# A change to a kernel

A Trainium2 kernel in raw Bass. Each change is traced through the code before it is run; then its result is given, and at the end why.

## The inputs

From the reference program:

~~~python
kernel_name = 'mk_adj_ffn_d2_adj_r2_067f51'
~~~

The reference program's inputs, by name, type and shape:

~~~text
x: float32 [2048, 256]
adj: float32 [2048, 2048]
L0_gnn_W_sa: float32 [256, 256]
L0_gnn_a_sa: float32 [1, 512]
L0_gnn_W_gcnb: float32 [256, 256]
L0_gnn_b_gcnb: float32 [256]
L0_gnn_Wa: float32 [1, 512]
L0_gnn_ba: float32 [1]
L0_gnn_Wb: float32 [1, 512]
L0_gnn_bb: float32 [1]
L0_ffn_gate_w: float32 [256, 8]
L0_ffn_gate_b: float32 [8]
L0_ffn_w1: float32 [8, 256, 1024]
L0_ffn_b1: float32 [8, 1024]
L0_ffn_w2: float32 [8, 1024, 256]
L0_ffn_b2: float32 [8, 256]
L1_gnn_W: float32 [4, 64, 64]
L1_gnn_V: float32 [4, 2, 64, 1]
L1_gnn_enc_bn_gamma: float32 [256]
L1_gnn_enc_bn_beta: float32 [256]
L1_gnn_enc_mlp_W: float32 [256, 256]
L1_gnn_enc_mlp_b: float32 [256]
L1_gnn_enc_mlp_bn_gamma: float32 [256]
L1_gnn_enc_mlp_bn_beta: float32 [256]
L1_gnn_dec_mlp_W: float32 [256, 256]
L1_gnn_dec_mlp_b: float32 [256]
L1_gnn_dec_mlp_bn_gamma: float32 [256]
L1_gnn_dec_mlp_bn_beta: float32 [256]
L1_ffn_Wg: float32 [256, 8]
L1_ffn_bg: float32 [8]
L1_ffn_W1: float32 [8, 256, 1024]
L1_ffn_b1: float32 [8, 1024]
L1_ffn_W2: float32 [8, 1024, 256]
L1_ffn_b2: float32 [8, 256]
~~~

## The kernel

This version passes the check below. Parts that the changes do not touch are left out, as marked.

~~~python
from contextlib import ExitStack
import concourse.bass as bass
from concourse import mybir
F32 = mybir.dt.float32
BF16 = mybir.dt.bfloat16
F32R = mybir.dt.float32r
I32 = mybir.dt.int32
U32 = mybir.dt.uint32
ALU = mybir.AluOpType
ACT = mybir.ActivationFunctionType
AX_X = mybir.AxisListType.X
P = 128
N = 2048
NT = N // P
D = 256
KC = D // P
E = 8
# ... lines 18 to 20 left out
BLK = 256
BT = BLK // P
NB = (TOP * N + E * (BLK - 1)) // BLK
H = 4
DH = D // H
LN_EPS = 1e-5
BN_EPS = 1e-6
ds = bass.ds
VEC_NAMES = ["L1_gnn_enc_bn_gamma", "L1_gnn_enc_bn_beta", "L1_gnn_enc_mlp_b", "L1_gnn_enc_mlp_bn_gamma",
             "L1_gnn_enc_mlp_bn_beta", "L1_gnn_dec_mlp_b", "L1_gnn_dec_mlp_bn_gamma", "L1_gnn_dec_mlp_bn_beta"]
VEC_COL = {name: 8 + KC * i for i, name in enumerate(VEC_NAMES)}
# ... lines 32 to 36 left out
        self.eng, self.sem, self.count = eng, sem, 0
    def did(self, ins):
        ins.then_inc(self.sem, 1)
        self.count += 1
    def settle(self):
        self.eng.wait_ge(self.sem, self.count)
    def link(self, ins):
        self.did(ins)
        self.settle()
# ... lines 46 to 50 left out
def layer_norm_vector(k, dve, chain, var_ready, std_ready, tile_ready, x_ready=None):
# ... lines 52 to 85 left out
def phase_load(k, I):
    nc = k.nc
    RING = 4
    with ExitStack() as ctx:
# ... lines 90 to 94 left out
        ps_adj = ctx.enter_context(nc.psum_tensor("ps_adj", [P, 4, 512], F32))
# ... lines 96 to 102 left out
        dve_done, var_ready, std_ready = k.sem("dve_done_a"), k.sem("var_a"), k.sem("std_a")
# ... lines 104 to 106 left out
        rows = [("L0_gnn_Wa", 0, 4), ("L0_gnn_Wb", 4, 4)] + [(n, VEC_COL[n], KC) for n in VEC_NAMES]
# ... lines 108 to 122 left out
            def _(sp):
                for q in range(4):
                    sp.dma_start(k.x[:, 4 * q:4 * q + 4, :], xv[:, 4 * q:4 * q + 4, :]).then_inc(x_in[q], 16)
                def load(i, u, first):
                    if not first:
                        sp.wait_ge(adj_ps, (i - RING + 1) * GR)
                    sp.dma_start(adj_rows[:, u, :], I["adj"][ds(i * P, P), :]).then_inc(adj_in[u], 16)
                for u in range(RING):
                    load(u, u, True)
                with sp.Fori(1, NT // RING) as g:
                    for u in range(RING):
                        load(g * RING + u, u, False)
                sp.wait_ge(b1_sb, 2)
                sp.dma_start(k.b1_dram, b1_cols[:]).then_inc(b1_out, 16)
                sp.wait_ge(b1_out, 16)
# ... lines 138 to 203 left out
            def _(dve):
                chain = Chain(dve, dve_done)
                layer_norm_vector(k, dve, chain, var_ready, std_ready, tile_ready, x_in)
                with dve.Fori(0, NT) as i:
                    for g in (1, 3):
                        dve.wait_ge(adj_ps, i * GR + g + 1)
                        nc.vector.tensor_copy(k.adjT[:, 4 * g:4 * g + 4, ds(i * P, P)],
                                              ps_adj[:, g, :].rearrange("p (j t) -> p j t", j=4)).then_inc(adj_sb_dve, 1)
def rows_of(I, name, count):
    src = I[name]
# ... lines 214 to 216 left out
def phase_gnn0(k, I):
    nc = k.nc
    HALF = NT // 2
    HW_ = HALF * P
    W = D + 2
    RING = 4
    with ExitStack() as ctx:
        def sb(name, shape, dt=F32):
            return ctx.enter_context(nc.sbuf_tensor(name, shape, dt))
# ... lines 226 to 241 left out
        inv = sb("inv", [P, HALF])
        dve_done, act_done = k.sem("dve_done_b"), k.sem("act_done_b")
        vec_ready, proj_ps, proj_sb = k.sem("vec_ready"), k.sem("proj_ps"), k.sem("proj_sb")
        left_ps, left_sb = k.sem("left_ps"), k.sem("left_sb")
        z_ready, leaky_ready, exp_ready = k.sem("z_ready"), k.sem("leaky_ready"), k.sem("exp_ready")
        edge_ready, edge_used = k.sem("edge_ready"), k.sem("edge_used")
# ... lines 248 to 250 left out
        with ExitStack() as pctx, nc.Block() as block:
            ps_h = pctx.enter_context(nc.psum_tensor("ps_h", [P, 2, 512], F32))
            ps_s = pctx.enter_context(nc.psum_tensor("ps_s", [P, 2, 512], F32))
            ps_left = pctx.enter_context(nc.psum_tensor("ps_left", [P, 4, 512], F32))
# ... lines 255 to 289 left out
            def _(pe):
                pe.wait_ge(vec_ready, 1)
                for n in range(NT):
                    if n >= 2:
                        pe.wait_ge(proj_sb, n - 1)
                    for c in range(KC):
                        nc.tensor.matmul(ps_h[:, n % 2, :], k.xnT[:, c, n * P:(n + 1) * P], k.w_cat[:, c, :],
                                         start=(c == 0), stop=(c == KC - 1))
                    for c in range(KC):
                        ins = nc.tensor.matmul(ps_s[:, n % 2, 0:6], k.xnT[:, c, n * P:(n + 1) * P], vec6[:, c, :],
                                               start=(c == 0), stop=(c == KC - 1))
                    ins.then_inc(proj_ps, 1)
                for q in range(4):
                    for c in range(KC):
                        ins = nc.tensor.matmul(ps_left[:, q, :], left_w[:, c, :], k.xnT[:, c, q * 512:(q + 1) * 512],
                                               start=(c == 0), stop=(c == KC - 1))
                    ins.then_inc(left_ps, 1)
            @block.scalar
            def _(act):
                for q in range(4):
                    act.wait_ge(left_ps, q + 1)
                    nc.scalar.activation(s_left[:, q * 512:(q + 1) * 512], ps_left[:, q, :], ACT.Copy).then_inc(left_sb, 1)
        with ExitStack() as pctx, nc.Block() as block:
            ps = pctx.enter_context(nc.psum_tensor("ps_half", [P, HALF, 512], F32))
            @block.tensor
            def _(pe):
                with pe.Fori(0, 2) as half:
                    for j in range(NT):
                        for i in range(HALF):
                            for part in range(3):
                                ins = nc.tensor.matmul(ps[:, i, 0:W], k.adjT[:, j, ds(half * HW_ + i * P, P)],
# ... lines 321 to 324 left out
                    for j in range(NT):
                        pe.wait_ge(edge_ready, half * NT + j + 1)
                        for i in range(HALF):
                            if j == 0:
                                pe.wait_ge(conv_sb, half * HALF + i + 1)
                            ins = nc.tensor.matmul(ps[:, i, 0:D + 1], ebuf[:, j % RING, i * P:(i + 1) * P], hA[:, j, :],
# ... lines 331 to 334 left out
            def _(act):
                with act.Fori(0, 2) as half:
                    def z_of(j):
# ... lines 338 to 340 left out
                        nc.scalar.activation(zbuf[:, j % 2, :], s_left[:, ds(half * HW_, HW_)], ACT.Identity,
                                             bias=s_right[:, j:j + 1]).then_inc(z_ready, 1)
# ... lines 343 to 413 left out
def block_norm(k, name):
    nc = k.nc
    with ExitStack() as ctx, nc.Block() as block:
        ps_xn = ctx.enter_context(nc.psum_tensor("ps_xn_" + name, [P, 2, 512], F32))
        dve_done, var_ready, std_ready = k.sem("dve_done_" + name), k.sem("var_" + name), k.sem("std_" + name)
        tile_ready, pair_ps, pair_sb = k.sem("tile_" + name), k.sem("pair_ps_" + name), k.sem("pair_sb_" + name)
        @block.vector
        def _(dve):
            layer_norm_vector(k, dve, Chain(dve, dve_done), var_ready, std_ready, tile_ready)
        @block.scalar
        def _(act):
            layer_norm_sqrt(k, act, var_ready, std_ready)
            transpose_xn_scalar(k, act, ps_xn, pair_ps, pair_sb)
        @block.tensor
        def _(pe):
            transpose_xn_tensor(k, pe, ps_xn, tile_ready, pair_ps, pair_sb)
def phase_route(k, layer):
    nc = k.nc
    name = f"r{layer}"
    with ExitStack() as ctx:
        def sb(nm, shape, dt=F32):
            return ctx.enter_context(nc.sbuf_tensor(f"{nm}_{name}", shape, dt))
# ... lines 436 to 441 left out
        both = sb("both", [P, NT, E])
# ... lines 443 to 450 left out
        ps_l = ctx.enter_context(nc.psum_tensor("ps_l" + name, [P, 512], F32))
# ... lines 452 to 454 left out
        dve_done, slots_ready, scattered = k.sem("dve_done_" + name), k.sem("slots_" + name), k.sem("scattered_" + name)
        flat = lambda t: t.rearrange("p n e -> p (n e)")
        with nc.Block() as block:
            @block.tensor
            def _(pe):
                for n in range(NT):
                    for c in range(KC):
                        ins = nc.tensor.matmul(ps_l[:, n * E:(n + 1) * E], k.xnT[:, c, n * P:(n + 1) * P],
                                               k.gate_w[:, layer, c, :], start=(c == 0), stop=(c == KC - 1))
                ins.then_inc(logit_ps, 1)
                pe.wait_ge(hot_ready, 1)
                nc.tensor.matmul(ps_c[:, 0, 0:NT * E], k.before[:], flat(both[:]), start=True, stop=True)
                nc.tensor.matmul(ps_c[:, 1, 0:NT * E], k.ones[:], flat(both[:]), start=True, stop=True).then_inc(count_ps, 1)
            @block.scalar
            def _(act):
                act.wait_ge(shifted, 1)
                nc.scalar.activation(flat(prob[:]), flat(prob[:]), ACT.Exp).then_inc(exped, 1)
                if layer == 0:
                    act.wait_ge(diff_ready, 1)
                    nc.scalar.activation(k.pair_w[:, :, 1], k.pair_w[:, :, 1], ACT.Exp).then_inc(diff_exp, 1)
# ... lines 475 to 545 left out
            def _(pool):
                pool.wait_ge(slots_ready, 1)
                for n in range(NT):
                    for c in range(TOP):
                        pool.indirect_dma_start(out=k.slots_in, out_offset=bass.IndirectOffsetOnAxis(ap=k.slot[:, c, n:n + 1], axis=0),
                                                in_=k.xn[:, n, :], in_offset=None).then_inc(scattered, 16)
                pool.wait_ge(scattered, 16 * TOP * NT)
# ... lines 553 to 557 left out
def phase_experts(k, layer, w1, w2, b2):
    nc = k.nc
    name = f"x{layer}"
    HC = FT // 2
    PAIRS = FT // 2
    with ExitStack() as ctx:
        def sb(nm, shape, dt=F32):
            return ctx.enter_context(nc.sbuf_tensor(f"{nm}_{name}", shape, dt))
# ... lines 566 to 571 left out
        rows = sb("rows", [P, 2, BT, D])
# ... lines 573 to 576 left out
        ps_t = ctx.enter_context(nc.psum_tensor("ps_t" + name, [P, 512], F32))
        ps_h = ctx.enter_context(nc.psum_tensor("ps_h" + name, [P, FT, BLK], F32))
        ps_y = ctx.enter_context(nc.psum_tensor("ps_y" + name, [P, BT, 512], F32))
# ... lines 580 to 595 left out
        with nc.Block() as block:
            @block.sync
            def _(sp):
                def step(b, u, past, one, two):
# ... lines 600 to 614 left out
                    sp.dma_start(b2_sb[:, u, :], b2[ds(e, 1), :].to_broadcast([P, D])).then_inc(w2_in[u], 16)
                run(step, sp)
            @block.tensor
            def _(pe):
                def turn(b, u, past, one):
                    pe.wait_ge(rows_in[u], 16 * (past + 1))
                    if one:
                        pe.wait_ge(rows_split, b)
                    for c in range(KC):
                        for s in range(BT):
                            ins = nc.tensor.transpose(ps_t[:, c * BLK + s * P:c * BLK + (s + 1) * P],
                                                      rows[:, u, s, c * P:(c + 1) * P], k.ident[:])
                    ins.then_inc(turned, 1)
                def products(b, u, past, one, more):
                    pe.wait_ge(rows_split, b + 1)
                    for m in range(FT):
# ... lines 631 to 634 left out
                        part = slice(m * P, (m + 1) * P)
                        for c in range(KC):
                            ins = split_products(nc, ps_h[:, m, :], (w1_hi[:, c, part], w1_lo[:, c, part]),
                                                 (rows_hi[:, u, c, :], rows_lo[:, u, c, :]), c == 0, c == KC - 1)
                        if m % 2 == 1:
                            ins.then_inc(hid_ps, 1)
                    if more:
                        turn(b + 1, 1 - u, past + u, True)
                    for m in range(FT):
# ... lines 644 to 647 left out
                        for s in range(BT):
                            if one and m == 0:
                                pe.wait_ge(y_sb, (b - 1) * BT + s + 1)
                            part = slice(s * P, (s + 1) * P)
                            ins = split_products(nc, ps_y[:, s, 0:D], (hid_hi[:, m, part], hid_lo[:, m, part]),
                                                 (w2_hi[:, m, :], w2_lo[:, m, :]), m == 0, m == FT - 1)
                        if m % HC == HC - 1:
                            ins.then_inc(y_ps, 1)
# ... lines 656 to 663 left out
            def _(act):
                def high_w1(b, u, past, one):
                    act.wait_ge(w1_in[u], 32 * (past + 1))
                    for h in range(2):
                        if one:
                            act.wait_ge(hid_ps, (b - 1) * PAIRS + 2 * h + 2)
                        chunk = slice(h * HC * P, (h + 1) * HC * P)
                        nc.scalar.activation(w1_hi[:, :, chunk], w1_sb[:, u, :, chunk], ACT.Copy).then_inc(w1_high, 1)
                def high_w2(b, u, past, h, one):
                    act.wait_ge(w2_in[u], 32 * (past + 1))
                    if one:
                        act.wait_ge(y_ps, (b - 1) * 2 + h + 1)
                    chunk = slice(h * HC, (h + 1) * HC)
                    nc.scalar.activation(w2_hi[:, chunk, :], w2_sb[:, u, chunk, :], ACT.Copy).then_inc(w2_high, 1)
# ... lines 678 to 682 left out
                def step(b, u, past, one, two, more=True):
                    for m in range(FT):
# ... lines 685 to 688 left out
                        nc.scalar.activation(hid[:, m, :], ps_h[:, m, :], ACT.Relu, bias=b1_sb[:, u, m:m + 1]).then_inc(hid_full, 1)
# ... lines 690 to 705 left out
            def _(dve):
# ... lines 707 to 711 left out
                def low_w1(b, u, past):
                    for h in range(2):
                        dve.wait_ge(w1_high, b * 2 + h + 1)
                        chunk = slice(h * HC * P, (h + 1) * HC * P)
                        v.tensor_tensor(w1_lo[:, :, chunk], w1_sb[:, u, :, chunk], w1_hi[:, :, chunk].bitcast(F32),
                                        ALU.subtract).then_inc(w1_split, 1)
                def low_w2(b, u, h):
                    dve.wait_ge(w2_high, b * 2 + h + 1)
                    chunk = slice(h * HC, (h + 1) * HC)
                    v.tensor_tensor(w2_lo[:, chunk, :], w2_sb[:, u, chunk, :], w2_hi[:, chunk, :].bitcast(F32),
                                    ALU.subtract).then_inc(w2_split, 1)
                def step(b, u, past, one, two, more=True):
# ... lines 724 to 734 left out
                    if more:
                        low_rows(b + 1, 1 - u)
                        low_w1(b + 1, 1 - u, past + u)
                        low_w2(b + 1, 1 - u, 0)
                    dve.wait_ge(w2_in[u], 32 * (past + 1))
                    dve.wait_ge(y_ps, b * 2 + 2)
                    if two:
                        dve.wait_ge(res_out[u], 16 * past)
                    for s in range(BT):
                        v.tensor_tensor(res[:, u, s, :], ps_y[:, s, 0:D], b2_sb[:, u, :], ALU.add).then_inc(y_sb, 1)
# ... lines 745 to 749 left out
                with dve.Fori(1, NB // 2) as g:
# ... lines 751 to 754 left out
            def _(pool):
                def step(b, u, past, one, two):
                    pool.wait_ge(y_sb, (b + 1) * BT)
                    pool.dma_start(k.slots_out[ds(b * BLK, BLK), :].rearrange("(s p) d -> p s d", p=P), res[:, u]).then_inc(res_out[u], 16)
                run(step, pool)
                pool.wait_ge(res_out[0], 16 * (NB // 2 + 1))
                pool.wait_ge(res_out[1], 16 * (NB // 2))
def phase_combine(k, layer, out=None):
    nc = k.nc
    name = f"c{layer}"
    RING = 4
    with ExitStack() as ctx, nc.Block() as block:
        got = ctx.enter_context(nc.sbuf_tensor("got_" + name, [P, RING, TOP, D], F32))
        fetched = [k.sem(f"fetched{u}_{name}") for u in range(RING)]
        added, stored = k.sem("added_" + name), k.sem("stored_" + name)
        @block.gpsimd
        def _(pool):
            for n in range(NT):
                if n >= RING:
                    pool.wait_ge(added, TOP * (n - RING + 1))
                for c in range(TOP):
                    pool.indirect_dma_start(out=got[:, n % RING, c, :], out_offset=None, in_=k.slots_out,
                                            in_offset=bass.IndirectOffsetOnAxis(ap=k.slot[:, c, n:n + 1], axis=0)).then_inc(fetched[n % RING], 16)
        @block.vector
        def _(dve):
            for n in range(NT):
                dve.wait_ge(fetched[n % RING], 32 * (n // RING + 1))
                for c in range(TOP):
                    if c:
                        dve.wait_ge(added, TOP * n + c)
                    nc.vector.scalar_tensor_tensor(out=k.x[:, n, :], in0=got[:, n % RING, c, :], scalar=k.pair_w[:, n, c:c + 1],
                                                   in1=k.x[:, n, :], op0=ALU.mult, op1=ALU.add).then_inc(added, 1)
        if out is not None:
            ov = out.rearrange("(n p) d -> p n d", p=P)
            @block.sync
            def _(sp):
                for q in range(4):
                    sp.wait_ge(added, TOP * 4 * (q + 1))
                    sp.dma_start(ov[:, 4 * q:4 * q + 4, :], k.x[:, 4 * q:4 * q + 4, :]).then_inc(stored, 16)
                sp.wait_ge(stored, 64)
def phase_gnn1_project(k, I, g):
    nc = k.nc
    with ExitStack() as ctx, nc.Block() as block:
        def sb(name, shape, dt=F32):
            return ctx.enter_context(nc.sbuf_tensor(name, shape, dt))
        head_w = sb("head_w", [P, KC, DH])
        head_v = sb("head_v", [P, KC, 2, DH])
        score_v = sb("score_v", [P, KC, 2])
        junk = sb("junk1", [P, DH])
        f1w = sb("f1w", [P, H, P])
        own_w = sb("own_w", [P, KC, P + 2])
        mlp_rows = sb("mlp_rows", [P, 2, KC, D])
# ... lines 807 to 812 stand in the diff
        g.f1_sb = f1_sb
        WIN = 6
        @block.sync
        def _(sp):
            sp.dma_start(head_w[:], I["L1_gnn_W"].rearrange("(c g) d e -> (g d) c e", g=2)).then_inc(w_in, 16)
            for half in range(2):
                sp.dma_start(head_v[half * DH:(half + 1) * DH].rearrange("p c s e -> p c (s e)"),
# ... lines 820 to 825 stand in the diff
            nc.gpsimd.memset(own_w[:], 0.0).then_inc(zeroed, 1)
            nc.gpsimd.memset(g.near[:, :, DH:2 * DH], 1.0).then_inc(ones_ready, 1)
            pool.wait_ge(ones_ready, 1)
        @block.vector
        def _(dve):
            v = nc.vector
            chain = Chain(dve, dve_done)
            dve.wait_ge(w_in, 16 * (WIN - 1))
            dve.wait_ge(zeroed, 2)
            for c in range(KC):
                for s in range(2):
                    chain.link(v.tensor_tensor_reduce(out=junk[:], in0=head_w[:, c, :], in1=head_v[:, c, s, :], scale=1.0, scalar=0.0,
                                                      op0=ALU.mult, op1=ALU.add, accum_out=score_v[:, c, s:s + 1]))
            for c in range(KC):
                for q in range(2):
                    part = slice(q * DH, (q + 1) * DH)
                    chain.did(v.tensor_copy(own_w[part, c, q * DH:(q + 1) * DH], head_w[part, c, :]))
                    chain.did(v.tensor_copy(own_w[part, c, P + q:P + q + 1], score_v[part, c, 1:2]))
                    chain.did(v.tensor_scalar(f1w[part, 2 * c + q, :], k.ones[part, :], score_v[part, c, 0:1], None, ALU.mult))
            chain.settle()
            v.engine_nop().then_inc(w_ready, 1)
            for n in range(NT):
                dve.wait_ge(proj_ps, n + 1)
                pv = ps_p[:, n % 2, 0:KC * (P + 2)].rearrange("p (c w) -> p c w", c=KC)
                v.tensor_copy(k.xn[:, n, :].rearrange("p (c w) -> p c w", c=KC), pv[:, :, 0:P]).then_inc(dve_done, 1)
                v.tensor_scalar(g.f2_half[:, n, :].rearrange("p (c w) -> p c w", c=KC), pv[:, :, P:P + 2], 0.5, None,
                                ALU.mult).then_inc(proj_sb, 1)
        @block.tensor
        def _(pe):
            pe.wait_ge(w_in, 16 * (WIN - 1))
            pe.wait_ge(w_ready, 1)
            for l in range(2):
                if l:
                    pe.wait_ge(turned_sb, l)
                for kc in range(KC):
                    for oc in range(KC):
                        ins = nc.tensor.transpose(ps_w[:, 0, kc * D + oc * P:kc * D + (oc + 1) * P], mlp_rows[:, l, oc, kc * P:(kc + 1) * P], k.ident[:])
                ins.then_inc(turned, 1)
            for c in range(KC):
                ins = nc.tensor.transpose(ps_w[:, 1, c * P:(c + 1) * P], own_w[:, c, 0:P], k.ident[:])
            ins.then_inc(turned, 1)
            for n in range(NT):
                if n >= 2:
                    pe.wait_ge(proj_sb, n - 1)
                for c in range(KC):
                    ins = nc.tensor.matmul(ps_p[:, n % 2, c * (P + 2):(c + 1) * (P + 2)], k.xnT[:, c, n * P:(n + 1) * P], own_w[:, c, :],
                                           start=True, stop=True)
                ins.then_inc(proj_ps, 1)
            for h in range(H):
                for q in range(4):
                    if h:
                        pe.wait_ge(f1_sb, 4 * (h - 1) + q + 1)
                    nc.tensor.matmul(ps_f[:, q, :], f1w[:, h, :], k.xnT[:, h // 2, q * 512:(q + 1) * 512],
                                     start=True, stop=True).then_inc(f1_ps, 1)
        @block.scalar
        def _(act):
            s = nc.scalar
            for l in range(2):
                act.wait_ge(turned, l + 1)
                s.activation(g.mlp_wT[:, l].rearrange("p c n -> p (c n)"), ps_w[:, 0, :], ACT.Copy).then_inc(turned_sb, 1)
            act.wait_ge(turned, 3)
            s.activation(g.head_wT[:].rearrange("p c n -> p (c n)"), ps_w[:, 1, 0:KC * P], ACT.Copy).then_inc(turned_sb, 1)
            for h in range(H):
                for q in range(4):
                    act.wait_ge(f1_ps, 4 * h + q + 1)
# ... lines 891 to 942 stand in the diff
            dve.sem_inc(sum_free, 2)
# ... lines 944 to 956 stand in the diff
            def divide(hp):
                chain.settle()
# ... lines 959 to 973 stand in the diff
                chain.settle()
                for piece in range(N // CH):
                    invert(1, piece)
# ... lines 977 to 984 stand in the diff
        tmp = ctx.enter_context(nc.sbuf_tensor("tmp_" + name, [P, KC], F32))
        scale = ctx.enter_context(nc.sbuf_tensor("scale_" + name, [P, KC], F32))
        shift = ctx.enter_context(nc.sbuf_tensor("shift_" + name, [P, KC], F32))
# ... lines 988 to 1005 stand in the diff
                chain.settle()
                v.tensor_scalar(var[:], mv[:, :, 1], BN_EPS, None, ALU.add).then_inc(var_ready, 1)
                norms[0] += 1
                dve.wait_ge(std_ready, norms[0])
                link(v.reciprocal(scale[:], std[:]))
                rstd_of(chain, v, scale[:], var[:], tmp[:], None)
# ... lines 1012 to 1065 stand in the diff
    with ExitStack() as ctx, nc.Block() as block:
        ps = ctx.enter_context(nc.psum_tensor("ps_back", [P, 4, 512], F32))
        back_ps, back_sb = k.sem("back_ps"), k.sem("back_sb")
        @block.tensor
        def _(pe):
            for n in range(NT):
                if n >= 4:
                    pe.wait_ge(back_sb, n - 3)
                for c in range(KC):
                    ins = nc.tensor.matmul(ps[:, n % 4, c * P:(c + 1) * P], k.xnT[:, c, n * P:(n + 1) * P], g.head_wT[:, c, :],
                                           start=True, stop=True)
                ins.then_inc(back_ps, 1)
        @block.scalar
        def _(act):
            for n in range(NT):
                act.wait_ge(back_ps, n + 1)
                nc.scalar.activation(k.xn[:, n, :], ps[:, n % 4, 0:D], ACT.Copy).then_inc(back_sb, 1)
def phase_residual(k):
    nc = k.nc
    with ExitStack() as ctx, nc.Block() as block:
        ps = ctx.enter_context(nc.psum_tensor("ps_res", [P, 4, 512], F32))
        res_ps, res_sb = k.sem("res_ps"), k.sem("res_sb")
        @block.tensor
        def _(pe):
            for n in range(NT):
                if n >= 4:
                    pe.wait_ge(res_sb, n - 3)
                for c in range(KC):
                    ins = nc.tensor.transpose(ps[:, n % 4, c * P:(c + 1) * P], k.xnT[:, c, n * P:(n + 1) * P], k.ident[:])
                ins.then_inc(res_ps, 1)
        @block.vector
        def _(dve):
            for n in range(NT):
                dve.wait_ge(res_ps, n + 1)
                nc.vector.tensor_tensor(k.x[:, n, :], k.x[:, n, :], ps[:, n % 4, 0:D], ALU.add).then_inc(res_sb, 1)
def gnn1(k, I):
    nc = k.nc
    with ExitStack() as ctx:
        def sb(name, shape, dt=F32):
# ... lines 1105 to 1110 stand in the diff
        g.head_wT = sb("head_wT", [P, KC, P])
        g.near = sb("near", [P, g.RING, 2 * DH])
        phase_gnn1_project(k, I, g)
        g.edge = sb("edge", [P, g.RING, N])
        g.inv = sb("inv1", [P, KC, N])
        phase_attend(k, g, "enc", True)
        phase_mlp(k, g, "enc_mlp", 0, VEC_COL["L1_gnn_enc_bn_gamma"], VEC_COL["L1_gnn_enc_mlp_b"], VEC_COL["L1_gnn_enc_mlp_bn_gamma"])
        phase_back(k, g)
        phase_attend(k, g, "dec", False)
        phase_mlp(k, g, "dec_mlp", 1, None, VEC_COL["L1_gnn_dec_mlp_b"], VEC_COL["L1_gnn_dec_mlp_bn_gamma"])
        phase_residual(k)
def build(nc, I, out, stop=99):
    with ExitStack() as ctx:
        def sb(name, shape, dt=F32):
            return ctx.enter_context(nc.sbuf_tensor(name, shape, dt))
# ... lines 1126 to 1134 left out
        k.sem = new_sem
        k.slots_in = nc.dram_tensor("slots_in", [NB * BLK, D], F32).ap()
        k.slots_out = nc.dram_tensor("slots_out", [NB * BLK, D], F32).ap()
        k.b1_dram = nc.dram_tensor("b1_dram", [P, 2, E * FT], F32).ap()
        k.x = sb("x", [P, NT, D])
        k.xn = sb("xn", [P, NT, D])
        k.xnT = sb("xnT", [P, KC, N])
        k.adjT = sb("adjT", [P, NT, N], BF16)
        k.ident, k.ones, k.before = sb("ident", [P, P]), sb("ones", [P, P]), sb("before", [P, P])
        k.iota_i, k.iota = sb("iota_i", [P, 32], I32), sb("iota", [P, 32])
        k.vec = sb("vec", [P, VEC_ROWS])
# ... lines 1146 to 1149 left out
        k.slot = sb("slot", [P, TOP, NT], I32)
        k.expert = sb("expert", [P, NB], I32)
        with ExitStack() as gctx:
            k.w_cat = gctx.enter_context(nc.sbuf_tensor("w_cat", [P, KC, 2 * D], F32))
            k.a_sa = gctx.enter_context(nc.sbuf_tensor("a_sa", [P, 2 * D], F32))
            k.b_gcnb = gctx.enter_context(nc.sbuf_tensor("b_gcnb", [P, D], F32))
            k.type_bias = gctx.enter_context(nc.sbuf_tensor("type_bias", [P, 2], F32))
# ... lines 1157 to 1180 left out
def kernel(**inputs):
# ... lines 1182 to 1186 left out
    for name in INPUTS:
        a = np.ascontiguousarray(inputs[name])
        arrays[f"in_{name}"] = a
        aps[name] = nc.dram_tensor(f"in_{name}", a.shape, mybir.dt.from_np(a.dtype), kind="ExternalInput").ap()
    out = nc.dram_tensor("out", (N, D), F32, kind="ExternalOutput").ap()
# ... lines 1192 to 1194 left out
~~~

## The check

Each version is built for the chip and then run in the instruction-level simulator with its race detector on. The run must end, and the outputs must be finite and agree with the reference within bounds. A version can fail by a data race, a semaphore race, a deadlock, NaN or inf, wrong values, a read of memory that it has not written, or a refusal by the build. The simulator fills memory that was never written with NaN and refuses most reads of bytes that still belong to an earlier tile.

## Change 1, to the kernel above

~~~diff
--- before.py
+++ after.py
@@ -807,6 +807,7 @@
         ps_w = ctx.enter_context(nc.psum_tensor("ps_w", [P, 2, 512], F32))
         ps_p = ctx.enter_context(nc.psum_tensor("ps_p", [P, 2, 512], F32))
         ps_f = ctx.enter_context(nc.psum_tensor("ps_f", [P, 4, 512], F32))
+        x_away = k.sem("x_away")
         w_in, zeroed, dve_done, w_ready = k.sem("w_in_p"), k.sem("zeroed_p"), k.sem("dve_done_p"), k.sem("w_ready_p")
         turned, turned_sb, proj_ps, proj_sb = k.sem("turned_p"), k.sem("turned_sb_p"), k.sem("proj_ps_p"), k.sem("proj_sb_p")
         f1_ps, f1_sb, ones_ready = k.sem("f1_ps"), k.sem("f1_sb"), k.sem("ones_ready_p")
@@ -820,6 +821,8 @@
                              I["L1_gnn_V"].rearrange("(c g) s e o -> g c (s e o)", g=2)[half:half + 1].to_broadcast([DH, KC, 2 * DH])).then_inc(w_in, 16)
             sp.dma_start(mlp_rows[:, 0], I["L1_gnn_enc_mlp_W"].rearrange("(c p) n -> p c n", p=P)).then_inc(w_in, 16)
             sp.dma_start(mlp_rows[:, 1], I["L1_gnn_dec_mlp_W"].rearrange("(c p) n -> p c n", p=P)).then_inc(w_in, 16)
+            sp.dma_start(k.x_dram, k.x[:]).then_inc(x_away, 16)
+            sp.wait_ge(x_away, 16)
         @block.gpsimd
         def _(pool):
             nc.gpsimd.memset(f1w[:], 0.0).then_inc(zeroed, 1)
@@ -891,52 +894,90 @@
                     s.activation(g.f1[:, h, q * 512:(q + 1) * 512], ps_f[:, q, :], ACT.Copy).then_inc(f1_sb, 1)
 def phase_attend(k, g, name, first):
     nc = k.nc
+    KEPT = g.KEPT
+    M = len(KEPT)
+    computed = [j for j in range(NT) if first or j not in KEPT]
+    C = len(computed)
+    steps = [(q, j) for q in range(2) for j in range(NT)]
+    def nth(q, j):
+        return q * C + computed.index(j)
+    def nth_kept(q, j):
+        return q * M + KEPT.index(j)
     with ExitStack() as ctx, nc.Block() as block:
         ps = ctx.enter_context(nc.psum_tensor("ps_att_" + name, [P, 2, N], F32))
         tanh_ready, exp_ready, edge_ready, edge_free = (k.sem(s + name) for s in ("tanh_", "exp_", "edge_r_", "edge_f_"))
         near_ready, sum_free, inv_done = k.sem("near_" + name), k.sem("sum_free_" + name), k.sem("inv_" + name)
-        divided = k.sem("divided_" + name)
+        divided, kept_free = k.sem("divided_" + name), k.sem("kept_f_" + name)
+        kept_moved = [k.sem(f"kept_moved{u}_{name}") for u in range(2)]
+        @block.sync
+        def _(sp):
+            with sp.Fori(0, H // 2) as hp:
+                for q in range(2):
+                    for j in KEPT:
+                        m = nth_kept(q, j)
+                        if first:
+                            sp.wait_ge(edge_ready, hp * (2 * NT) + (q * NT + j + 1))
+                            sp.dma_start(k.kept_dram[ds(hp * (2 * M) + m, 1)].rearrange("o p t -> p (o t)"), g.kept[:, m % 2, :]).then_inc(kept_moved[m % 2], 16)
+                        else:
+                            sp.wait_ge(kept_free, hp * (2 * M) + (m + 1))
+                            sp.dma_start(g.kept[:, m % 2, :], k.kept_dram[ds(hp * (2 * M) + m, 1)].rearrange("o p t -> p (o t)")).then_inc(kept_moved[m % 2], 16)
+            for u in range(2):
+                sp.wait_ge(kept_moved[u], 16 * H * M // 2)
         @block.scalar
         def _(act):
             with act.Fori(0, H // 2) as hp:
                 def tanh_of(q, j):
-                    s = hp * (2 * NT) + (q * NT + j)
-                    slot = j % g.RING
+                    c = nth(q, j)
                     act.wait_ge(g.f1_sb, 4 * H)
-                    act.wait_ge(edge_free, s + 1)
-                    nc.scalar.activation(g.edge[:, slot, :], g.f1[:, ds(hp * 2 + q, 1), :].rearrange("p o t -> p (o t)"), ACT.Tanh,
+                    act.wait_ge(edge_free, hp * (2 * C) + (c + 1))
+                    nc.scalar.activation(g.edge[:, c % g.RING, :], g.f1[:, ds(hp * 2 + q, 1), :].rearrange("p o t -> p (o t)"), ACT.Tanh,
                                          scale=0.5, bias=g.f2_half[:, j, ds(hp * 2 + q, 1)]).then_inc(tanh_ready, 1)
                 def exp_of(q, j):
-                    act.wait_ge(tanh_ready, hp * (2 * NT) + (q * NT + j + 1))
-                    nc.scalar.activation(g.edge[:, j % g.RING, :], g.edge[:, j % g.RING, :], ACT.Exp, scale=0.5).then_inc(exp_ready, 1)
-                steps = [(q, j) for q in range(2) for j in range(NT)]
-                tanh_of(0, 0)
-                for i, (q, j) in enumerate(steps):
-                    if i + 1 < len(steps):
-                        tanh_of(*steps[i + 1])
+                    c = nth(q, j)
+                    act.wait_ge(tanh_ready, hp * (2 * C) + (c + 1))
+                    nc.scalar.activation(g.edge[:, c % g.RING, :], g.edge[:, c % g.RING, :], ACT.Exp, scale=0.5).then_inc(exp_ready, 1)
+                mine = [(q, j) for q in range(2) for j in computed]
+                tanh_of(*mine[0])
+                for i, (q, j) in enumerate(mine):
+                    if i + 1 < len(mine):
+                        tanh_of(*mine[i + 1])
                     exp_of(q, j)
         @block.gpsimd
         def _(pool):
             with pool.Fori(0, H // 2) as hp:
-                for q in range(2):
-                    for j in range(NT):
-                        s = hp * (2 * NT) + (q * NT + j)
-                        pool.wait_ge(edge_free, s + 1)
-                        nc.gpsimd.tensor_copy(g.near[:, j % g.RING, 0:DH], k.xn[:, j, ds((hp * 2 + q) * DH, DH)]).then_inc(near_ready, 1)
+                for i, (q, j) in enumerate(steps):
+                    qq, jj = steps[i - g.RING]
+                    wrap = 1 if i < g.RING else 0
+                    if jj in computed:
+                        pool.wait_ge(edge_free, hp * (2 * C) + (nth(qq, jj) - wrap * 2 * C + 1 + g.RING))
+                    else:
+                        pool.wait_ge(kept_free, hp * (2 * M) + (nth_kept(qq, jj) - wrap * 2 * M + 1 + 2))
+                    nc.gpsimd.tensor_copy(g.near[:, j % g.RING, 0:DH], k.xn[:, j, ds((hp * 2 + q) * DH, DH)]).then_inc(near_ready, 1)
         @block.tensor
         def _(pe):
             pe.sem_inc(edge_free, g.RING)
+            pe.sem_inc(kept_free, 2)
             with pe.Fori(0, H // 2) as hp:
-                for q in range(2):
-                    pe.wait_ge(sum_free, hp * 2 + (q + 1))
-                    for j in range(NT):
-                        s = hp * (2 * NT) + (q * NT + j)
-                        pe.wait_ge(near_ready, s + 1)
-                        pe.wait_ge(edge_ready, s + 1)
-                        for i in range(4):
-                            ins = nc.tensor.matmul(ps[:, q, i * 512:(i + 1) * 512], g.near[:, j % g.RING, :],
-                                                   g.edge[:, j % g.RING, i * 512:(i + 1) * 512], start=(j == 0), stop=(j == NT - 1))
-                        ins.then_inc(edge_free, 1)
+                for q, j in steps:
+                    if j == 0:
+                        pe.wait_ge(sum_free, hp * 2 + (q + 1))
+                    pe.wait_ge(near_ready, hp * (2 * NT) + (q * NT + j + 1))
+                    if j in computed:
+                        pe.wait_ge(edge_ready, hp * (2 * C) + (nth(q, j) + 1))
+                    else:
+                        m = nth_kept(q, j)
+                        pe.wait_ge(kept_moved[m % 2], hp * (16 * M) + 16 * (m // 2 + 1))
+                    edge = g.kept[:, nth_kept(q, j) % 2, :] if j in KEPT else g.edge[:, nth(q, j) % g.RING, :]
+                    for i in range(4):
+                        chunk = slice(i * 512, (i + 1) * 512)
+                        if first:
+                            ins = nc.tensor.matmul(ps[:, q, chunk], g.near[:, j % g.RING, :], edge[:, chunk],
+                                                   start=(j == 0), stop=(j == NT - 1))
+                        else:
+                            half = slice(i % 2 * DH, i % 2 * DH + DH)
+                            ins = nc.tensor.matmul(ps[half, q, chunk], g.near[:, j % g.RING, 0:DH], edge[:, chunk],
+                                                   start=(j == 0), stop=(j == NT - 1))
+                    ins.then_inc(edge_free if j in computed else kept_free, 1)
         @block.vector
         def _(dve):
             v = nc.vector
@@ -944,13 +985,17 @@
             chain = Chain(dve, inv_done)
             CH = 256
             def copy_out(hp, q):
-                dve.wait_ge(edge_free, (2 * hp + q + 1) * NT + g.RING)
+                dve.wait_ge(edge_free, (2 * hp + q + 1) * C + g.RING)
                 rows = slice(q * DH, (q + 1) * DH)
                 if first:
                     chain.did(v.tensor_scalar(g.inv[rows, hp, :], ps[DH:2 * DH, q, :], 1e-30, None, ALU.max))
                     v.tensor_copy(k.xnT[rows, hp, :], ps[0:DH, q, :]).then_inc(sum_free, 1)
                 else:
-                    v.tensor_tensor(k.xnT[rows, hp, :], ps[0:DH, q, :], g.inv[rows, hp, :], ALU.mult).then_inc(sum_free, 1)
+                    chunks = lambda t, odd: t.rearrange("p (a b t) -> p a b t", b=2, t=512)[:, :, odd, :]
+                    for odd in range(2):
+                        ins = v.tensor_tensor(chunks(k.xnT[rows, hp, :], odd), chunks(ps[odd * DH:(odd + 1) * DH, q, :], odd),
+                                              chunks(g.inv[rows, hp, :], odd), ALU.mult)
+                    ins.then_inc(sum_free, 1)
             def invert(hp, piece):
                 part = slice(piece * CH, (piece + 1) * CH)
                 chain.did(v.reciprocal(g.inv[:, hp, part], g.inv[:, hp, part]))
@@ -959,15 +1004,25 @@
                 dve.wait_ge(sum_free, 2 * hp + 4)
                 v.tensor_tensor(k.xnT[:, hp, :], k.xnT[:, hp, :], g.inv[:, hp, :], ALU.mult).then_inc(divided, 1)
             for h in range(H):
-                for j in range(NT):
-                    dve.wait_ge(exp_ready, h * NT + j + 1)
-                    v.tensor_tensor(g.edge[:, j % g.RING, :], g.edge[:, j % g.RING, :], k.adjT[:, j, :], ALU.mult).then_inc(edge_ready, 1)
-                    if h and j == 2:
+                for turn, j in enumerate(computed):
+                    n = h * C + turn
+                    dve.wait_ge(exp_ready, n + 1)
+                    slot = g.edge[:, n % g.RING, :]
+                    masked = slot
+                    if j in KEPT:
+                        m = h * M + KEPT.index(j)
+                        masked = g.kept[:, m % 2, :]
+                        if m >= 2:
+                            last = (m - 2) // M * NT + KEPT[(m - 2) % M]
+                            dve.wait_ge(edge_free, last + 1 + g.RING)
+                            dve.wait_ge(kept_moved[m % 2], 16 * (m // 2))
+                    v.tensor_tensor(masked, slot, k.adjT[:, j, :], ALU.mult).then_inc(edge_ready, 1)
+                    if h and turn == 2:
                         copy_out((h - 1) // 2, (h - 1) % 2)
                         chain.settle()
-                    if first and h == 2 and 4 <= j < 4 + N // CH:
-                        invert(0, j - 4)
-                    if first and h == 2 and j == 4 + N // CH:
+                    if first and h == 2 and 4 <= turn < 4 + N // CH:
+                        invert(0, turn - 4)
+                    if first and h == 2 and turn == 4 + N // CH:
                         divide(0)
             copy_out(1, 1)
             if first:
@@ -977,8 +1032,10 @@
                 divide(1)
 def phase_mlp(k, g, name, layer, pre_gamma, bias, gamma):
     nc = k.nc
+    CH = 512
+    pieces = [(q, c) for q in range(N // CH) for c in range(KC)]
     with ExitStack() as ctx, nc.Block() as block:
-        stats = ctx.enter_context(nc.sbuf_tensor("stats_" + name, [P, KC, 4, 6], F32))
+        stats = ctx.enter_context(nc.sbuf_tensor("stats_" + name, [P, KC, N // CH, 6], F32))
         mv = ctx.enter_context(nc.sbuf_tensor("mv_" + name, [P, KC, 2], F32))
         var = ctx.enter_context(nc.sbuf_tensor("var_" + name, [P, KC], F32))
         std = ctx.enter_context(nc.sbuf_tensor("std_" + name, [P, KC], F32))
@@ -988,18 +1045,26 @@
         ps = ctx.enter_context(nc.psum_tensor("ps_mlp_" + name, [P, KC, N], F32))
         dve_done, var_ready, std_ready = k.sem("dve_done_" + name), k.sem("var_" + name), k.sem("std_" + name)
         neg_ready, neg_exp, x_ready, mlp_ps = k.sem("neg_" + name), k.sem("neg_exp_" + name), k.sem("x_ready_" + name), k.sem("mlp_ps_" + name)
+        biased, upper_ready, sum_ready = k.sem("biased_" + name), k.sem("upper_" + name), k.sem("sum_" + name)
         low, high = g.edge[:, 0:KC, :], g.edge[:, KC:2 * KC, :]
         pre_elu = pre_gamma is None
+        past = len(pieces) if pre_elu else 0
+        part = lambda t, q, c: t[:, c, q * CH:(q + 1) * CH]
+        if pre_elu:
+            x_back = k.sem("x_back")
+            @block.sync
+            def _(sp):
+                sp.dma_start(k.x[:], k.x_dram).then_inc(x_back, 16)
+                sp.wait_ge(x_back, 16)
         @block.vector
         def _(dve):
             v = nc.vector
             chain = Chain(dve, dve_done)
             link = chain.link
             norms = [0]
-            def batch_norm(col):
-                for c in range(KC):
-                    for q in range(4):
-                        chain.did(v.bn_stats(stats[:, c, q, :], k.xnT[:, c, q * 512:(q + 1) * 512]))
+            def piece_stats(src, q, c):
+                chain.did(v.bn_stats(stats[:, c, q, :], part(src, q, c)))
+            def scale_and_shift(col):
                 chain.settle()
                 for c in range(KC):
                     chain.did(v.bn_aggr(mv[:, c, :], stats[:, c]))
@@ -1012,54 +1077,89 @@
                 link(v.tensor_tensor(scale[:], scale[:], k.vec[:, col:col + KC], ALU.mult))
                 link(v.tensor_tensor(shift[:], mv[:, :, 0], scale[:], ALU.mult))
                 link(v.tensor_tensor(shift[:], k.vec[:, col + KC:col + 2 * KC], shift[:], ALU.subtract))
-                for c in range(KC):
-                    chain.did(v.tensor_scalar(k.xnT[:, c, :], k.xnT[:, c, :], scale[:, c:c + 1], shift[:, c:c + 1], ALU.mult, ALU.add))
-                chain.settle()
             if pre_elu:
-                for c in range(KC):
-                    v.tensor_scalar(low[:, c, :], k.xnT[:, c, :], 0.0, None, ALU.min).then_inc(neg_ready, 1)
-                for c in range(KC):
-                    link(v.tensor_scalar(k.xnT[:, c, :], k.xnT[:, c, :], 0.0, None, ALU.max))
-                    dve.wait_ge(neg_exp, c + 1)
-                    link(v.scalar_tensor_tensor(out=k.xnT[:, c, :], in0=low[:, c, :], scalar=-1.0, in1=k.xnT[:, c, :], op0=ALU.add, op1=ALU.add))
+                maxed = {}
+                def open_elu(i):
+                    x = part(k.xnT, *pieces[i])
+                    v.tensor_scalar(part(low, *pieces[i]), x, 0.0, None, ALU.min).then_inc(neg_ready, 1)
+                    chain.did(v.tensor_scalar(x, x, 0.0, None, ALU.max))
+                    maxed[i] = chain.count
+                open_elu(0)
+                for i in range(len(pieces)):
+                    if i + 1 < len(pieces):
+                        open_elu(i + 1)
+                    x = part(k.xnT, *pieces[i])
+                    dve.wait_ge(dve_done, maxed[i])
+                    dve.wait_ge(neg_exp, i + 1)
+                    v.scalar_tensor_tensor(out=x, in0=part(low, *pieces[i]), scalar=-1.0, in1=x, op0=ALU.add, op1=ALU.add).then_inc(x_ready, 1)
             else:
-                batch_norm(pre_gamma)
-            v.engine_nop().then_inc(x_ready, 1)
-            done = KC if pre_elu else 0
-            dve.wait_ge(mlp_ps, KC)
+                for q, c in pieces:
+                    piece_stats(k.xnT, q, c)
+                scale_and_shift(pre_gamma)
+                for q, c in pieces:
+                    x = part(k.xnT, q, c)
+                    v.tensor_scalar(x, x, scale[:, c:c + 1], shift[:, c:c + 1], ALU.mult, ALU.add).then_inc(x_ready, 1)
+            def lower(i):
+                q, c = pieces[i]
+                dve.wait_ge(biased, i + 1)
+                if pre_elu and i == 0:
+                    dve.wait_ge(x_ready, len(pieces))
+                v.tensor_scalar(part(low, q, c), part(high, q, c), 0.0, None, ALU.min).then_inc(neg_ready, 1)
+                v.tensor_scalar(part(high, q, c), part(high, q, c), 0.0, None, ALU.max).then_inc(upper_ready, 1)
+            summed = {}
+            lower(0)
+            for i in range(len(pieces)):
+                if i + 1 < len(pieces):
+                    lower(i + 1)
+                y = part(high, *pieces[i])
+                dve.wait_ge(sum_ready, i + 1)
+                dve.wait_ge(neg_exp, past + i + 1)
+                chain.did(v.scalar_tensor_tensor(out=y, in0=part(low, *pieces[i]), scalar=-1.0, in1=y, op0=ALU.add, op1=ALU.add))
+                summed[i] = chain.count
+                if i:
+                    dve.wait_ge(dve_done, summed[i - 1])
+                    piece_stats(high, *pieces[i - 1])
+            chain.settle()
+            piece_stats(high, *pieces[-1])
+            scale_and_shift(gamma)
             for c in range(KC):
-                v.tensor_scalar(low[:, c, :], ps[:, c, :], k.vec[:, bias + c:bias + c + 1], 0.0, ALU.add, ALU.min).then_inc(neg_ready, 1)
-            for c in range(KC):
-                link(v.tensor_scalar(high[:, c, :], ps[:, c, :], k.vec[:, bias + c:bias + c + 1], 0.0, ALU.add, ALU.max))
-                link(v.tensor_tensor(k.xnT[:, c, :], k.xnT[:, c, :], high[:, c, :], ALU.add))
-                dve.wait_ge(neg_exp, done + c + 1)
-                link(v.scalar_tensor_tensor(out=k.xnT[:, c, :], in0=low[:, c, :], scalar=-1.0, in1=k.xnT[:, c, :], op0=ALU.add, op1=ALU.add))
-            batch_norm(gamma)
+                chain.did(v.tensor_scalar(k.xnT[:, c, :], high[:, c, :], scale[:, c:c + 1], shift[:, c:c + 1], ALU.mult, ALU.add))
+            chain.settle()
         @block.scalar
         def _(act):
             s = nc.scalar
-            done = 0
             if pre_elu:
-                for c in range(KC):
-                    act.wait_ge(neg_ready, c + 1)
-                    s.activation(low[:, c, :], low[:, c, :], ACT.Exp).then_inc(neg_exp, 1)
-                done = KC
+                for i in range(len(pieces)):
+                    act.wait_ge(neg_ready, i + 1)
+                    s.activation(part(low, *pieces[i]), part(low, *pieces[i]), ACT.Exp).then_inc(neg_exp, 1)
             else:
                 act.wait_ge(var_ready, 1)
                 s.activation(std[:], var[:], ACT.Sqrt).then_inc(std_ready, 1)
-            for c in range(KC):
-                act.wait_ge(neg_ready, done + c + 1)
-                s.activation(low[:, c, :], low[:, c, :], ACT.Exp).then_inc(neg_exp, 1)
+            def add_bias(i):
+                q, c = pieces[i]
+                act.wait_ge(mlp_ps, i + 1)
+                s.activation(part(high, q, c), part(ps, q, c), ACT.Identity, bias=k.vec[:, bias + c:bias + c + 1]).then_inc(biased, 1)
+            add_bias(0)
+            for i, (q, c) in enumerate(pieces):
+                if i + 1 < len(pieces):
+                    add_bias(i + 1)
+                act.wait_ge(neg_ready, past + i + 1)
+                s.activation(part(low, q, c), part(low, q, c), ACT.Exp).then_inc(neg_exp, 1)
             act.wait_ge(var_ready, 1 if pre_elu else 2)
             s.activation(std[:], var[:], ACT.Sqrt).then_inc(std_ready, 1)
+        @block.gpsimd
+        def _(pool):
+            for i, (q, c) in enumerate(pieces):
+                pool.wait_ge(upper_ready, i + 1)
+                y = part(high, q, c)
+                nc.gpsimd.tensor_tensor(y, y, part(k.xnT, q, c), ALU.add).then_inc(sum_ready, 1)
         @block.tensor
         def _(pe):
-            pe.wait_ge(x_ready, 1)
-            for oc in range(KC):
-                for q in range(4):
-                    for kc in range(KC):
-                        ins = nc.tensor.matmul(ps[:, oc, q * 512:(q + 1) * 512], g.mlp_wT[:, layer, kc, oc * P:(oc + 1) * P],
-                                               k.xnT[:, kc, q * 512:(q + 1) * 512], start=(kc == 0), stop=(kc == KC - 1))
+            for q, c in pieces:
+                pe.wait_ge(x_ready, KC * (q + 1))
+                for kc in range(KC):
+                    ins = nc.tensor.matmul(part(ps, q, c), g.mlp_wT[:, layer, kc, c * P:(c + 1) * P], part(k.xnT, q, kc),
+                                           start=(kc == 0), stop=(kc == KC - 1))
                 ins.then_inc(mlp_ps, 1)
 def phase_back(k, g):
     nc = k.nc
@@ -1105,6 +1205,10 @@
             return ctx.enter_context(nc.sbuf_tensor(name, shape, dt))
         g = Shared()
         g.RING = 4
+        g.KEPT = list(range(1, NT - g.RING, 2))
+        k.kept_dram = nc.dram_tensor("kept_dram", [H * len(g.KEPT), P, N], F32).ap()
+        k.x_dram = nc.dram_tensor("x_dram", [P, NT, D], F32).ap()
+        g.kept = k.x[:].rearrange("p (u m) d -> p u (m d)", u=2)
         g.f1 = sb("f1", [P, H, N])
         g.f2_half = sb("f2_half", [P, NT, H])
         g.mlp_wT = sb("mlp_wT", [P, 2, KC, D])
~~~

### Trace

1. The diff, in order.
 - project: semaphore `x_away`; SP copies `k.x` to `k.x_dram` and waits.
 - attend: `KEPT` tiles go through `g.kept` (a view of `k.x`) and `k.kept_dram`. New semaphores are `kept_free` and `kept_moved[0..1]`. The slot index becomes `c % g.RING`; near waits are rewritten; in dec the matmul uses 64 columns at `ps[half, q, chunk]` and `copy_out` is split by `odd`.
 - mlp: work is cut into 8 pieces, with `biased`, `upper_ready`, `sum_ready`, a Pool add and `x_back`.
 - gnn1: defines `KEPT`, two DRAM tensors and `g.kept`.

2. Sizes. `range(1, NT - g.RING, 2)` gives 1,3,5,7,9,11, so M=6 and `kept_dram` has 24 rows. In enc C=16. In dec `computed` is 0,2,4,6,8,10,12,13,14,15, so C=10. `k.x` holds 16*256=4096 floats per partition, so `g.kept` is two slots of 2048. No SBUF is added, and `stats` keeps `N // CH` = 4.

3. Does anything need `k.x` while it is scratch? It is saved under `x_away` >= 16 before the project block ends. The printed gnn1 phases between use `k.xn` and `k.xnT`. In dec phase_mlp, `sp.dma_start(k.x[:], k.x_dram).then_inc(x_back, 16)` is followed by a wait, in a block after the last kept user. Only `phase_residual` then reads it. Closed.

4. Enc, writing a kept slot. Suspicion: may DVE overwrite a slot still being read by PE or the store?
 - m=0,1 need no wait.
 - m=2 (h=0, j=5): `last`=1, so edge_free >= 1+1+4=6, which is the initial 4 plus steps 0 and 1. `kept_moved[0]` >= 16 is the store of m=0.
 - m=6 (h=1, j=1): m-2=4, `last`=9, edge_free >= 14; `kept_moved[0]` >= 48, which is m=0,2,4.
 - m=23 (h=3, j=11): m-2=21, `last`=3*16+7=55, edge_free >= 60; `kept_moved[1]` >= 176, eleven stores.
 
 Two stores never share a semaphore in flight, because store m+2 follows the DVE write that waited for store m. Both readers are covered.

5. SP in enc waits `hp * (2 * NT) + (q * NT + j + 1)` on `edge_ready`. All 16 tiles increment it in order, so the count means that tile's multiply is complete. The edge slot that multiply read is reused by `tanh_of` only at edge_free >= c+1, meaning PE finished step c-4, itself behind `edge_ready`. The final wait 16*4*6//2 = 192 equals twelve stores per parity.

6. Dec, loading kept slots. SP waits kept_free >= m+1 with initial 2: m=0,1 pass, m=2 needs 3 (kept step 0 consumed), and hp=1, m=0 needs 13 = 2+11, meaning kept step 10 consumed. PE waits `hp * (16 * M) + 16 * (m // 2 + 1)`: hp=0, m=0 is 16; m=11 is 96; hp=1, m=0 is 112. Six loads per parity per trip give 96. Counts agree, and the DRAM row hp*12+m is the same in both phases. Enc stores finished before dec begins.

7. Dec edge slots. Does C=10 break the ring across heads? ACT uses (q*10+idx)%4 inside a trip; a trip has 20 steps, divisible by 4. DVE uses (h*10+turn)%4; with h=2hp+q this is the same residue. The waits hp*20+c+1 likewise agree: hp=1, c=0 needs 21 = 4+17, step 16 consumed, which is the previous tenant of slot 0.

8. Near slots. i=0: `steps[-4]` is (1,12). Enc: 28-32+5=1, met by the initial 4 on hp=0. Dec: nth=16, 16-20+5=1, and hp=1 asks 21 = 4+17, step nth 16 done. i=5 in dec: predecessor (0,1) is kept, kept_free >= 3. i=31: predecessor (1,11), kept_free >= hp*12+14 = 2+12. The wrapped predecessors j=12..15 are all computed, so no kept wrap occurs. Closed.

9. Dec matmul. `ps[half, q, chunk]` puts chunks 0,2 on partitions 0-63 and chunks 1,3 on 64-127, each in its own bank of 512 floats. One group runs per bank, `start` at j=0 and `stop` at j=15. Output at partition 64 with 64 columns is a legal column position, since the Trainium skill on TensorE lets the output start partition pick a column tile in 32-strips. In `copy_out`, `[:, :, odd, :]` takes chunks odd and odd+2 from the matching partitions. One PSUM input is used, and `g.inv` and the output share `rows`.

10. `sum_free` is attached to the second multiply only. May PE overwrite the even banks early? Both run on VectorE, whose queue the Trainium skill (PSUM) calls strict FIFO. The skill adds that VectorE flushes its pipeline between such ops, so the second op's completion covers the first one's PSUM reads. Dec edge_free for `copy_out` counts only computed tiles, but j=15 is computed and last, and matmuls complete in program order, so kept ones are included.

11. Cycles in attend: DVE at turn 2 waits for PE to finish head h-1, whose edges, near tiles and loads are already issued; PE at head h wants `sum_free` h+1, given at head h-1 turn 2. ACT runs at most one tanh ahead. No cycle.

12. mlp enc. x_ready reaches 8; PE waits 2,4,6,8, so both kc pieces are ready. `mlp_ps` i+1 gates ACT `add_bias`, then `biased`, then DVE. ACT issues add_bias(1) before waiting for neg_ready 1, and DVE lower(1) needs biased 2: available. DVE min and max read `high` in order, then Pool adds `xnT` after `upper_ready`. The sum waits `sum_ready` and `neg_exp`. Pool's min/max hazard closes by the same FIFO order as step 10. Stats of i-1 wait `summed[i-1]`; the last one settles first.

13. mlp dec. Suspicion: does `lower(0)` overwrite `low` while the pre-ELU sum reads it? `dve.wait_ge(x_ready, len(pieces))` closes it. Pre-ELU: `maxed[i]` is waited before the sum reads x, and `neg_exp` i+1 before it reads `low`. neg_ready and neg_exp continue at 9 with `past`=8; each has one incrementing engine in fixed order.

14. Final write of `xnT` from `high`: DVE has waited `sum_ready` 8 (Pool reads done) and `biased` 8 (all matmuls done). The value max(z,0)+x+exp(min(z,0))-1 matches the removed code. `std_ready` and `var_ready` counts are still 2 and 1. Pool's operands are all SBUF.

15. Fourteen semaphores are added; `new_sem` and many declarations are left out, so the total cannot be formed. `rearrange("o p t -> p (o t)")` merges a size-1 dimension, which loses no addressing information.

16. Every count traced agrees. The riskiest new access is DVE rewriting `g.kept` in enc, closed by `dve.wait_ge(kept_moved[m % 2], 16 * (m // 2))` with the `edge_free` wait above it. The forecast is a pass, with remaining doubt on builder limits and unseen lines.

Verdict before the run: it passes the check (chance of passing: 83 in 100).

### Result

The version passed the check.

## Why change 1 passed

A near version failed with a data race:

~~~text
PsumBankConflict: PSUM bank conflict (core 0): Activation READ(ps_mlp_enc_mlp) and the earlier DVE READ(ps_mlp_enc_mlp) both use PSUM bank 0, partitions 0-31, and nothing orders them: the earlier instruction is DVE instruction #1112 and engine Activation is only synchronized with DVE instructions through #1105.
[cut]
~~~

From that version to this one:

~~~diff
--- before.py
+++ after.py
@@ -1046,5 +1046,5 @@
         dve_done, var_ready, std_ready = k.sem("dve_done_" + name), k.sem("var_" + name), k.sem("std_" + name)
         neg_ready, neg_exp, x_ready, mlp_ps = k.sem("neg_" + name), k.sem("neg_exp_" + name), k.sem("x_ready_" + name), k.sem("mlp_ps_" + name)
-        relu_ready, sum_ready = k.sem("relu_" + name), k.sem("sum_" + name)
+        biased, upper_ready, sum_ready = k.sem("biased_" + name), k.sem("upper_" + name), k.sem("sum_" + name)
         low, high = g.edge[:, 0:KC, :], g.edge[:, KC:2 * KC, :]
         pre_elu = pre_gamma is None
@@ -1102,8 +1102,9 @@
             def lower(i):
                 q, c = pieces[i]
-                dve.wait_ge(mlp_ps, i + 1)
+                dve.wait_ge(biased, i + 1)
                 if pre_elu and i == 0:
                     dve.wait_ge(x_ready, len(pieces))
-                v.tensor_scalar(part(low, q, c), part(ps, q, c), k.vec[:, bias + c:bias + c + 1], 0.0, ALU.add, ALU.min).then_inc(neg_ready, 1)
+                v.tensor_scalar(part(low, q, c), part(high, q, c), 0.0, None, ALU.min).then_inc(neg_ready, 1)
+                v.tensor_scalar(part(high, q, c), part(high, q, c), 0.0, None, ALU.max).then_inc(upper_ready, 1)
             summed = {}
             lower(0)
@@ -1135,7 +1136,12 @@
                 act.wait_ge(var_ready, 1)
                 s.activation(std[:], var[:], ACT.Sqrt).then_inc(std_ready, 1)
+            def add_bias(i):
+                q, c = pieces[i]
+                act.wait_ge(mlp_ps, i + 1)
+                s.activation(part(high, q, c), part(ps, q, c), ACT.Identity, bias=k.vec[:, bias + c:bias + c + 1]).then_inc(biased, 1)
+            add_bias(0)
             for i, (q, c) in enumerate(pieces):
-                act.wait_ge(mlp_ps, i + 1)
-                s.activation(part(high, q, c), part(ps, q, c), ACT.Relu, bias=k.vec[:, bias + c:bias + c + 1]).then_inc(relu_ready, 1)
+                if i + 1 < len(pieces):
+                    add_bias(i + 1)
                 act.wait_ge(neg_ready, past + i + 1)
                 s.activation(part(low, q, c), part(low, q, c), ACT.Exp).then_inc(neg_exp, 1)
@@ -1145,5 +1151,5 @@
         def _(pool):
             for i, (q, c) in enumerate(pieces):
-                pool.wait_ge(relu_ready, i + 1)
+                pool.wait_ge(upper_ready, i + 1)
                 y = part(high, q, c)
                 nc.gpsimd.tensor_tensor(y, y, part(k.xnT, q, c), ALU.add).then_inc(sum_ready, 1)
~~~

The MLP result in `ps` is needed twice, for `max(z,0)` and for `exp(min(z,0))`, so it is easy to let two engines read one PSUM bank together. In the near version both did. Its DVE `lower` read `part(ps, q, c)` after `dve.wait_ge(mlp_ps, i + 1)`, and its ACT Relu read the same piece after the same count. Both waited for the matmuls; neither waited for the other. The message names Activation and DVE READs of `ps_mlp_enc_mlp` in bank 0, ordered only through DVE #1105 while the read is #1112. The piece is likely `(0, 0)`.

Here `add_bias` is the only printed reader of `ps`: it writes `part(high, q, c)` with `.then_inc(biased, 1)`. DVE now starts `lower` with `dve.wait_ge(biased, i + 1)` and takes both min and max from `high` in SBUF. ACT's read waits for the matmuls through `mlp_ps`, and the eight pieces of 512 floats occupy eight separate banks, so PE filling a later piece is in another bank.

The deciding rule is that two engines may not touch one PSUM bank and quadrant unordered, reads against reads included. It comes from the message and from the Trainium skill's PSUM page, which agree.

The trace in hindsight. The forecast was right. Step 12 decided this place: it follows `mlp_ps` to `add_bias`, then `biased`, then DVE reading `high`. It did not ask the PSUM bank question that broke the near version, and step 16 named the rewriting of `g.kept` as the riskiest access instead.

The counts recompute: `last` 55 with waits 60 and 176 for m=23, 192 at SP's end, 13 = 2+11, 21 = 4+17, and fourteen new semaphores.

Step 3's "Only `phase_residual` then reads it" holds for the printed gnn1 phases; `phase_combine` also reads `k.x`, and the order in `build` is left out. Step 15 left the semaphore total open. The result settles that the build accepts the total and the `rearrange` forms, and that the check found no fault in the 64-column matmuls. It settles nothing about a chip.

To carry over. When an epilogue is split between ScalarE and VectorE, check that each PSUM bank has one reading engine, or that a semaphore orders the two readers; a shared wait on the matmul count does not order them.
